# A change to a kernel

A Trainium2 kernel in raw Bass. Each change is traced through the code before it is run; then its result is given, and at the end why.

## The inputs

From the reference program:

~~~python
kernel_name = 'mk_rec_standalone_d1_rec_r8_9c35a6'
_drawn_inputs = setup_inputs
def setup_inputs(seed: int=0):
    np.random.seed(seed)
    _w = jnp.asarray
    def _rec_inputs():
        import jax
        import jax.numpy as jnp
        _rk = jax.random.key(seed)
        r_goods = -6.35064e-05 + 0.99983 * jax.random.normal(jax.random.fold_in(_rk, 1), (2048, 200, 32), jnp.float32)
        r_candidate_ad = -0.00499425 + 1.0058 * jax.random.normal(jax.random.fold_in(_rk, 2), (2048, 32), jnp.float32)
        return (r_goods, r_candidate_ad)
    r_goods, r_candidate_ad = _rec_inputs()
    def _L0_rec_setup():
        import jax, jax.numpy as jnp
        import numpy as np
        B, N, K = (1024, 200, 32)
        HID = 36
        IN_DIM = K * (K + 2)
        key = jax.random.key(seed)
        ks = jax.random.split(key, 4)
        candidate_ad = jax.random.normal(ks[0], (B, K), dtype=jnp.float32)
        goods = jax.random.normal(ks[1], (B, N, K), dtype=jnp.float32)
        W1 = jax.random.normal(ks[2], (IN_DIM, HID), dtype=jnp.float32) * (1.0 / np.sqrt(IN_DIM))
        b1 = jnp.zeros((HID,), dtype=jnp.float32)
        W2 = jax.random.normal(ks[3], (HID, 1), dtype=jnp.float32) * (1.0 / np.sqrt(HID))
        b2 = jnp.zeros((1,), dtype=jnp.float32)
        return {'candidate_ad': candidate_ad, 'goods': goods, 'W1': W1, 'b1': b1, 'W2': W2, 'b2': b2}
    _L0_rec_all = _L0_rec_setup()
    _L0_rec_in = {k: v for k, v in _L0_rec_all.items() if k in ('W1', 'b1', 'W2', 'b2')}
    del _L0_rec_all
    return {'r_goods': r_goods, 'r_candidate_ad': r_candidate_ad, 'L0_rec_W1': _L0_rec_in['W1'], 'L0_rec_b1': _L0_rec_in['b1'], 'L0_rec_W2': _L0_rec_in['W2'], 'L0_rec_b2': _L0_rec_in['b2']}
def setup_inputs(seed=0):
    import zlib
    import numpy as np
    out = dict(_drawn_inputs(seed))
    spreads = {'L0_rec_b1': (0.0, 0.352)}
    factors = {}
    for name, (base, spread) in spreads.items():
        noise = np.random.default_rng([zlib.crc32(name.encode()), seed]).standard_normal(out[name].shape)
        drawn = base * np.exp(spread * noise) if base else spread * noise
        out[name] = jnp.asarray(drawn.astype(out[name].dtype))
    for name, factor in factors.items():
        out[name] = (out[name] * factor).astype(out[name].dtype)
    return out
~~~

## The kernel

This version passes the check below.

~~~python
from contextlib import ExitStack
import concourse.bass as bass
from concourse import mybir
F32 = mybir.dt.float32
BF16 = mybir.dt.bfloat16
ALU = mybir.AluOpType
ACT = mybir.ActivationFunctionType
P = 128
B, N, K, H = 2048, 200, 32, 36
HM = 32
HX = H - HM
UNITS = B // 4
PAIR_U = 8
PAIRS = UNITS // PAIR_U
G_SLOTS = 8
A_SLOTS = 3
LAG = 3
T_MAIN = HM // 4
BANK = 512
STORE = 16
C_W1G = 0
C_W1C = C_W1G + H
C_W1X = C_W1C + HM
C_B1M = C_W1X + 64
C_B1X = C_B1M + 1
C_W2M = C_B1X + 1
C_W2X = C_W2M + 64
C_B2 = C_W2X + 128
C_M1 = C_B2 + 1
C_M2 = C_M1 + 1
C_ALL = C_M2 + 1
def build(nc, goods_t, cand_r, cand_u, w1_outer, small, pick, out_t):
    with ExitStack() as ctx:
        def sb(name, shape, dt=F32):
            return ctx.enter_context(nc.sbuf_tensor(name, shape, dt))
        def ps(name, shape):
            return ctx.enter_context(nc.psum_tensor(name, shape, F32))
        def sem(name):
            return ctx.enter_context(nc.semaphore(name))
        goods = sb("goods", [P, G_SLOTS, PAIR_U, N])
        wm = sb("wm", [P, UNITS, HM])
        wx = sb("wx", [P, UNITS // 2, 3, 16])
        act = sb("act", [P, A_SLOTS, 4, 2 * N])
        actx = sb("actx", [P, A_SLOTS, N])
        consts = sb("consts", [P, C_ALL])
        pick_sb = sb("pick_sb", [P, PAIR_U, P], BF16)
        bias = sb("bias", [P, 4, PAIRS, 2])
        biasx = sb("biasx", [P, PAIRS])
        whole = sb("whole", [P, 2, N])
        rest = sb("rest", [P, N])
        top = sb("top", [P, N], BF16)
        mid = sb("mid", [P, N], BF16)
        stack = sb("stack", [P, 2, N], BF16)
        out_stage = sb("out_stage", [P, UNITS])
        early = act[:, :, :, :].rearrange("p a r n -> p (a r n)")
        cand = early[:, 0:4 * UNITS].rearrange("p (r u) -> p r u", r=4)
        candu = early[:, 4 * UNITS:5 * UNITS]
        w1 = early[:, 5 * UNITS:5 * UNITS + (T_MAIN + 1) * K].rearrange("p (t j) -> p t j", j=K)
        w1g = consts[:, C_W1G:C_W1C]
        w1c = consts[:, C_W1C:C_W1X]
        w1x = consts[:, C_W1X:C_B1M].rearrange("p (s m) -> p s m", s=2)
        b1m = consts[:, C_B1M:C_B1X]
        b1x = consts[:, C_B1X:C_W2M]
        w2m = consts[:, C_W2M:C_W2X].rearrange("p (s m) -> p s m", s=2)
        w2x = consts[:, C_W2X:C_B2].rearrange("p (r m) -> p r m", r=4)
        b2 = consts[:, C_B2:C_M1]
        m1 = consts[:, C_M1:C_M2]
        m2 = consts[:, C_M2:C_ALL]
        z_ps = ps("z_ps", [P, 4, BANK])
        x_ps = ps("x_ps", [P, BANK])
        w_ps = ps("w_ps", [P, BANK])
        s_ps = [ps(f"s_ps{i}", [P, BANK]) for i in range(2)]
        def wb_bank(t, x):
            return z_ps[:, x, :] if t % 2 == 0 else (x_ps, w_ps, s_ps[0], s_ps[1])[x][:, :]
        def wx_block(r, x):
            out = wx[32 * r:32 * r + 32, :, 0::2, HX * r + x]
            return out.rearrange("j (p c) s -> j p s c", c=4)
        def wb_units(x):
            return wb_bank(T_MAIN, x).rearrange("j (p s c) -> j p s c", s=2, c=4)
        consts_loaded = sem("consts_loaded")
        cand_loaded = sem("cand_loaded")
        candu_loaded = sem("candu_loaded")
        w1_loaded = sem("w1_loaded")
        pick_loaded = sem("pick_loaded")
        goods_loaded = [sem(f"goods_loaded{i}") for i in range(G_SLOTS)]
        out_stored = sem("out_stored")
        wx_zeroed = sem("wx_zeroed")
        wb_made = sem("wb_made")
        wb_kept = [sem("wb_kept_act"), sem("wb_kept_dve")]
        bias_made = sem("bias_made")
        bias_kept = sem("bias_kept")
        z_done = sem("z_done")
        x_done = sem("x_done")
        act_done = sem("act_done")
        actx_done = sem("actx_done")
        w_done = sem("w_done")
        w_kept = sem("w_kept")
        part_step = sem("part_step")
        s_done = sem("s_done")
        pooled = sem("pooled")
        block = ctx.enter_context(nc.Block())
        def kept_main(t, x):
            return 2 * t + x // 2 + 1
        KEPT_ALL = 2 * T_MAIN + 8
        @block.sync
        def _(sp):
            sp.dma_start(cand[:, :, :], cand_r[:, :, :]).then_inc(cand_loaded, 16)
            sp.dma_start(candu[:, :], cand_u[:, :]).then_inc(candu_loaded, 16)
            for p in range(PAIRS):
                if p >= G_SLOTS:
                    sp.wait_ge(pooled, 4 * (p - G_SLOTS + 1))
                sp.dma_start(goods[:, p % G_SLOTS, :, :].rearrange("p u n -> p (u n)"),
                             goods_t[:, PAIR_U * N * p:PAIR_U * N * (p + 1)]
                             ).then_inc(goods_loaded[p % G_SLOTS], 16)
                q = p - G_SLOTS
                if q >= 0 and q % STORE == STORE - 1:
                    first = PAIR_U * (q + 1 - STORE)
                    sp.dma_start(out_t[:, first:first + PAIR_U * STORE],
                                 out_stage[:, first:first + PAIR_U * STORE]).then_inc(out_stored, 16)
            sp.wait_ge(pooled, 4 * PAIRS)
            first = PAIR_U * (PAIRS - STORE)
            sp.dma_start(out_t[:, first:], out_stage[:, first:]).then_inc(out_stored, 16)
            sp.wait_ge(out_stored, 16 * (PAIRS // STORE))
        @block.gpsimd
        def _(pool):
            nc.gpsimd.memset(wx[:, :, :, :], 0.0).then_inc(wx_zeroed, 1)
            pool.wait_ge(consts_loaded, 16)
            for q in range(PAIRS):
                pool.wait_ge(w_kept, q + 1)
                nc.gpsimd.tensor_scalar(top[:, :], whole[:, q % 2, :], m1, None, ALU.mult).then_inc(part_step, 1)
                pool.wait_ge(part_step, 4 * q + 1)
                nc.gpsimd.tensor_tensor(rest[:, :], whole[:, q % 2, :], top[:, :], ALU.subtract).then_inc(part_step, 1)
                pool.wait_ge(part_step, 4 * q + 2)
                nc.gpsimd.tensor_scalar(mid[:, :], rest[:, :], m2, None, ALU.mult).then_inc(part_step, 1)
                pool.wait_ge(part_step, 4 * q + 3)
                if q >= 2:
                    pool.wait_ge(s_done, 4 * (q - 1))
                nc.gpsimd.tensor_tensor(stack[:, q % 2, :], rest[:, :], mid[:, :], ALU.subtract).then_inc(part_step, 1)
        @block.tensor
        def _(pe):
            pe.wait_ge(w1_loaded, 16)
            pe.wait_ge(cand_loaded, 16)
            for t in range(T_MAIN + 1):
                for x in range(4):
                    if t >= 2:
                        pe.wait_ge(wb_kept[x % 2], kept_main(t - 2, x))
                    for c in range(4):
                        last = nc.tensor.matmul(wb_bank(t, x)[32 * c:32 * c + 32, :], w1[32 * x:32 * x + 32, t, :],
                                                cand[32 * x:32 * x + 32, c, :], start=True, stop=True)
                    last.then_inc(wb_made, 1)
            pe.wait_ge(consts_loaded, 16)
            pe.wait_ge(wb_kept[0], kept_main(T_MAIN - 1, 0))
            for c in range(4):
                src = cand[0:K, :, :].rearrange("i r (p s c) -> i c r p s", s=2, c=4)
                last = nc.tensor.matmul(x_ps[32 * c:32 * c + 32, :], w1c[0:K, :], src[:, c],
                                        start=True, stop=True)
            last.then_inc(bias_made, 1)
            pe.wait_ge(candu_loaded, 16)
            pe.wait_ge(wb_kept[1], kept_main(T_MAIN - 1, 1))
            for s in range(2):
                for c in range(4):
                    src = candu[:, :].rearrange("i (p s c) -> i s c p", s=2, c=4)
                    last = nc.tensor.matmul(w_ps[32 * c:32 * c + 32, 0:PAIRS], w1x[:, s, :], src[:, s, c],
                                            start=s == 0, stop=s == 1)
            last.then_inc(bias_made, 1)
            pe.wait_ge(wb_kept[0], KEPT_ALL)
            pe.wait_ge(wb_kept[1], KEPT_ALL)
            pe.wait_ge(pick_loaded, 16)
            def products(p):
                pe.wait_ge(goods_loaded[p % G_SLOTS], 16 * (p // G_SLOTS + 1))
                for s in range(2):
                    for r in range(4):
                        if s == 0 and p >= 1:
                            pe.wait_ge(act_done, 4 * (p - 1) + r + 1)
                        for c in range(4):
                            last = nc.tensor.matmul(z_ps[32 * c:32 * c + 32, r, N * s:N * s + N],
                                                    wm[32 * r:32 * r + 32, PAIR_U * p + 4 * s + c, :],
                                                    goods[32 * r:32 * r + 32, p % G_SLOTS, 4 * s + c, :],
                                                    start=True, stop=True)
                        if s == 1:
                            last.then_inc(z_done, 1)
            def products_x(p, s):
                if s == 0:
                    if p == 0:
                        pe.wait_ge(bias_kept, 1)
                    else:
                        pe.wait_ge(actx_done, p)
                for c in range(4):
                    left = wx[:, 4 * p + c, s:s + 2, :].rearrange("p b m -> p (b m)")
                    last = nc.tensor.matmul(x_ps[32 * c:32 * c + 32, 0:N], left,
                                            goods[:, p % G_SLOTS, 4 * s + c, :], start=s == 0, stop=s == 1)
                if s == 1:
                    last.then_inc(x_done, 1)
            def row_sums(p, step):
                if step == 0:
                    if p == 0:
                        pe.wait_ge(bias_kept, 2)
                    else:
                        pe.wait_ge(w_kept, p)
                    pe.wait_ge(act_done, 4 * p + 4)
                if step == 2:
                    pe.wait_ge(actx_done, p + 1)
                for r in range(4):
                    if step < 2:
                        left, right = w2m[:, step, :], act[:, p % A_SLOTS, r, N * step:N * step + N]
                    else:
                        left, right = w2x[:, r, :], actx[:, p % A_SLOTS, :]
                    last = nc.tensor.matmul(w_ps[32 * r:32 * r + 32, 0:N], left, right,
                                            start=step == 0, stop=step == 2)
                if step == 2:
                    last.then_inc(w_done, 1)
            def spread(q, f):
                if f == 0:
                    pe.wait_ge(part_step, 4 * q + 4)
                if 4 * q + f >= 2:
                    pe.wait_ge(pooled, 4 * q + f - 1)
                for i in range(2):
                    v = 2 * f + i
                    last = nc.tensor.matmul(s_ps[f % 2][:, N * i:N * i + N], pick_sb[:, v, :], stack[:, q % 2, :],
                                            start=True, stop=True)
                last.then_inc(s_done, 1)
            for p in range(PAIRS + LAG):
                q = p - LAG
                if p < PAIRS:
                    products(p)
                if q >= 0:
                    spread(q, 0)
                    spread(q, 1)
                if 1 <= p <= PAIRS:
                    for step in range(3):
                        row_sums(p - 1, step)
                if p < PAIRS:
                    products_x(p, 0)
                    products_x(p, 1)
                if q >= 0:
                    spread(q, 2)
                    spread(q, 3)
        @block.scalar
        def _(sc):
            sc.dma_start(w1[:, :, :], w1_outer[:, :, :]).then_inc(w1_loaded, 16)
            sc.dma_start(consts[:, :], small[:, :]).then_inc(consts_loaded, 16)
            sc.dma_start(pick_sb[:, :, :], pick[:, :, :]).then_inc(pick_loaded, 16)
            sc.wait_ge(consts_loaded, 16)
            for t in range(T_MAIN):
                for x in (0, 2):
                    sc.wait_ge(wb_made, 4 * t + x + 1)
                    h = 4 * t + x
                    nc.scalar.activation(wm[:, :, h], wb_bank(t, x), ACT.Identity,
                                         bias=w1g[:, h:h + 1]).then_inc(wb_kept[0], 1)
            sc.wait_ge(wx_zeroed, 1)
            for x in (0, 2):
                sc.wait_ge(wb_made, 4 * T_MAIN + x + 1)
                for r in range(4):
                    rows = slice(32 * r, 32 * r + 32)
                    nc.scalar.activation(wx_block(r, x), wb_units(x)[rows], ACT.Identity,
                                         bias=w1g[rows, HM + x:HM + x + 1]).then_inc(wb_kept[0], 1)
            sc.wait_ge(bias_kept, 2)
            for p in range(PAIRS):
                if p >= A_SLOTS:
                    sc.wait_ge(w_done, p - A_SLOTS + 1)
                for r in range(4):
                    sc.wait_ge(z_done, 4 * p + r + 1)
                    for s in range(2):
                        last = nc.scalar.activation(act[:, p % A_SLOTS, r, N * s:N * s + N],
                                                    z_ps[:, r, N * s:N * s + N], ACT.Sigmoid,
                                                    bias=bias[:, r, p, s:s + 1])
                    last.then_inc(act_done, 1)
                sc.wait_ge(x_done, p + 1)
                nc.scalar.activation(actx[:, p % A_SLOTS, :], x_ps[:, 0:N], ACT.Sigmoid,
                                     bias=biasx[:, p:p + 1]).then_inc(actx_done, 1)
        @block.vector
        def _(dve):
            dve.wait_ge(consts_loaded, 16)
            for t in range(T_MAIN):
                for x in (1, 3):
                    dve.wait_ge(wb_made, 4 * t + x + 1)
                    h = 4 * t + x
                    nc.vector.tensor_scalar(wm[:, :, h], wb_bank(t, x), w1g[:, h:h + 1], None,
                                            ALU.add).then_inc(wb_kept[1], 1)
            dve.wait_ge(wx_zeroed, 1)
            for x in (1, 3):
                dve.wait_ge(wb_made, 4 * T_MAIN + x + 1)
                for r in range(4):
                    rows = slice(32 * r, 32 * r + 32)
                    nc.vector.tensor_scalar(wx_block(r, x), wb_units(x)[rows],
                                            w1g[rows, HM + x:HM + x + 1], None, ALU.add).then_inc(wb_kept[1], 1)
            dve.wait_ge(bias_made, 1)
            nc.vector.tensor_scalar(bias[:, :, :, :].rearrange("p r q s -> p (r q s)"), x_ps[:, :], b1m, None,
                                    ALU.add).then_inc(bias_kept, 1)
            dve.wait_ge(bias_made, 2)
            nc.vector.tensor_scalar(biasx[:, :], w_ps[:, 0:PAIRS], b1x, None, ALU.add).then_inc(bias_kept, 1)
            def keep(p):
                dve.wait_ge(w_done, p + 1)
                if p >= 2:
                    dve.wait_ge(part_step, 4 * (p - 2) + 2)
                nc.vector.tensor_scalar(whole[:, p % 2, :], w_ps[:, 0:N], b2, None, ALU.add).then_inc(w_kept, 1)
            def pool_units(q, f):
                dve.wait_ge(s_done, 4 * q + f + 1)
                for i in range(2):
                    v = 2 * f + i
                    u = PAIR_U * q + v
                    last = nc.vector.tensor_tensor_reduce(
                        goods[:, q % G_SLOTS, v, :], s_ps[f % 2][:, N * i:N * i + N], goods[:, q % G_SLOTS, v, :],
                        1.0, 0.0, ALU.mult, ALU.add, out_stage[:, u:u + 1])
                last.then_inc(pooled, 1)
            for p in range(PAIRS + LAG):
                q = p - LAG
                if q >= 0:
                    pool_units(q, 0)
                    pool_units(q, 1)
                if 1 <= p <= PAIRS:
                    keep(p - 1)
                if q >= 0:
                    pool_units(q, 2)
                    pool_units(q, 3)
def kernel(r_goods, r_candidate_ad, L0_rec_W1, L0_rec_b1, L0_rec_W2, L0_rec_b2):
    import numpy as np
    import concourse.bacc as bacc
    from concourse.bass_utils import run_bass_kernel_spmd
    f32 = np.float32
    w1 = np.asarray(L0_rec_W1)
    b1 = np.asarray(L0_rec_b1)
    w2 = np.asarray(L0_rec_W2)[:, 0]
    w1_cand, w1_goods, w1_out = w1[:K], w1[K:2 * K], w1[2 * K:].reshape(K, K, H)
    goods = np.asarray(r_goods).reshape(UNITS, 4, N, K)
    goods_t = np.ascontiguousarray(goods.transpose(1, 3, 0, 2)).reshape(P, UNITS * N)
    by_unit = np.asarray(r_candidate_ad).reshape(UNITS, 4, K).transpose(1, 2, 0)
    cand_u = np.ascontiguousarray(by_unit).reshape(P, UNITS)
    cand_r = np.ascontiguousarray(np.tile(by_unit.transpose(1, 0, 2), (4, 1, 1)))
    w1_outer = np.ascontiguousarray(
        w1_out.reshape(K, K, T_MAIN + 1, 4).transpose(3, 0, 2, 1)).reshape(P, T_MAIN + 1, K)
    small = np.zeros((P, C_ALL), f32)
    small[:, C_W1G:C_W1C] = np.tile(w1_goods, (4, 1))
    small[:, C_W1C:C_W1X] = np.tile(w1_cand[:, :HM], (4, 1))
    w1x = np.zeros((4, K, 2, 2, 4, HX), f32)
    w2m = np.zeros((4, HM, 2, 32), f32)
    w2x = np.zeros((4, 2, 4, HX, 4, 32), f32)
    masks = np.zeros((4, 32, 2), f32)
    pick = np.zeros((4, 32, PAIR_U, 4, 32), mybir.dt.np(BF16))
    for r in range(4):
        for s in range(2):
            w1x[r, :, s, s, r, :] = w1_cand[:, HM:]
            for c in range(4):
                v = 4 * s + c
                w2m[c, :, s, 3 * v:3 * v + 3] = w2[:HM, None]
                w2x[c, s, r, :, r, 3 * v:3 * v + 3] = w2[HM:, None]
                pick[r, 3 * v:3 * v + 3, v, r, :] = 1.0
                masks[r, 3 * v + 1:3 * v + 3, 0] = 1.0
                masks[r, 3 * v + 2, 1] = 1.0
    small[:, C_W1X:C_B1M] = w1x.reshape(P, 64)
    small[:, C_B1M] = np.tile(b1[:HM], 4)
    small[:, C_B1X] = np.tile(b1[HM:], 32)
    small[:, C_W2M:C_W2X] = w2m.reshape(P, 64)
    small[:, C_W2X:C_B2] = w2x.reshape(P, 128)
    small[:, C_B2] = np.asarray(L0_rec_b2)[0]
    small[:, C_M1:C_ALL] = masks.reshape(P, 2)
    nc = bacc.Bacc("TRN2", target_bir_lowering=False, num_devices=1)
    arrays, args = {}, []
    for name, a in (("goods_t", goods_t), ("cand_r", cand_r), ("cand_u", cand_u), ("w1_outer", w1_outer),
                    ("small", small), ("pick", pick.reshape(P, PAIR_U, P))):
        arrays[name] = a
        args.append(nc.dram_tensor(name, a.shape, mybir.dt.from_np(a.dtype), kind="ExternalInput").ap())
    out_t = nc.dram_tensor("out_t", (P, UNITS), F32, kind="ExternalOutput").ap()
    build(nc, *args, out_t)
    r = run_bass_kernel_spmd(nc, [arrays], core_ids=[0])
    got = np.asarray(r.results[0]["out_t"]).reshape(4, K, UNITS).transpose(2, 0, 1)
    return np.ascontiguousarray(got.reshape(B, K))
~~~

## The check

Each version is built for the chip and then run in the instruction-level simulator with its race detector on. The run must end, and the outputs must be finite and agree with the reference within bounds. A version can fail by a data race, a semaphore race, a deadlock, NaN or inf, wrong values, a read of memory that it has not written, or a refusal by the build. The simulator fills memory that was never written with NaN and refuses most reads of bytes that still belong to an earlier tile.

## Change 1, to the kernel above

~~~diff
--- before.py
+++ after.py
@@ -12,12 +12,15 @@
 UNITS = B // 4
 PAIR_U = 8
 PAIRS = UNITS // PAIR_U
-G_SLOTS = 8
+G_SLOTS = 7
 A_SLOTS = 3
 LAG = 3
 T_MAIN = HM // 4
 BANK = 512
 STORE = 16
+WX_CHUNK = 8
+WX_AHEAD = 2
+RUN = 16
 C_W1G = 0
 C_W1C = C_W1G + H
 C_W1X = C_W1C + HM
@@ -38,7 +41,9 @@
         def sem(name):
             return ctx.enter_context(nc.semaphore(name))
         goods = sb("goods", [P, G_SLOTS, PAIR_U, N])
-        wm = sb("wm", [P, UNITS, HM])
+        wm = sb("wm", [P, UNITS // RUN, HM, RUN])
+        wxd = sb("wxd", [P, UNITS // 2, 2, HX])
+        warm = sb("warm", [P, 1])
         wx = sb("wx", [P, UNITS // 2, 3, 16])
         act = sb("act", [P, A_SLOTS, 4, 2 * N])
         actx = sb("actx", [P, A_SLOTS, N])
@@ -70,13 +75,17 @@
         x_ps = ps("x_ps", [P, BANK])
         w_ps = ps("w_ps", [P, BANK])
         s_ps = [ps(f"s_ps{i}", [P, BANK]) for i in range(2)]
-        def wb_bank(t, x):
-            return z_ps[:, x, :] if t % 2 == 0 else (x_ps, w_ps, s_ps[0], s_ps[1])[x][:, :]
-        def wx_block(r, x):
-            out = wx[32 * r:32 * r + 32, :, 0::2, HX * r + x]
-            return out.rearrange("j (p c) s -> j p s c", c=4)
+        def wb_bank(i, x):
+            return z_ps[:, x, :] if i % 2 == 0 else (x_ps, w_ps, s_ps[0], s_ps[1])[x][:, :]
+        STEPS = [T_MAIN] + list(range(T_MAIN))
+        def wxd_units(x):
+            return wxd[:, :, :, x].rearrange("j (p c) s -> j p s c", c=4)
         def wb_units(x):
-            return wb_bank(T_MAIN, x).rearrange("j (p s c) -> j p s c", s=2, c=4)
+            return wb_bank(0, x).rearrange("j (p s c) -> j p s c", s=2, c=4)
+        def wm_units(h):
+            return wm[:, :, h, :]
+        def wb_runs(i, x):
+            return wb_bank(i, x).rearrange("j (a b) -> j a b", b=RUN)
         consts_loaded = sem("consts_loaded")
         cand_loaded = sem("cand_loaded")
         candu_loaded = sem("candu_loaded")
@@ -84,7 +93,8 @@
         pick_loaded = sem("pick_loaded")
         goods_loaded = [sem(f"goods_loaded{i}") for i in range(G_SLOTS)]
         out_stored = sem("out_stored")
-        wx_zeroed = sem("wx_zeroed")
+        warm_set = sem("warm_set")
+        wx_step = sem("wx_step")
         wb_made = sem("wb_made")
         wb_kept = [sem("wb_kept_act"), sem("wb_kept_dve")]
         bias_made = sem("bias_made")
@@ -99,13 +109,17 @@
         s_done = sem("s_done")
         pooled = sem("pooled")
         block = ctx.enter_context(nc.Block())
-        def kept_main(t, x):
-            return 2 * t + x // 2 + 1
-        KEPT_ALL = 2 * T_MAIN + 8
+        def kept(i, x):
+            return 2 * i + x // 2 + 1
+        KEPT_ALL = 2 * (T_MAIN + 1)
+        def laid_out(k):
+            return 1 + 4 * (k + 1)
         @block.sync
         def _(sp):
             sp.dma_start(cand[:, :, :], cand_r[:, :, :]).then_inc(cand_loaded, 16)
             sp.dma_start(candu[:, :], cand_u[:, :]).then_inc(candu_loaded, 16)
+            sp.wait_ge(w1_loaded, 16)
+            sp.wait_ge(consts_loaded, 16)
             for p in range(PAIRS):
                 if p >= G_SLOTS:
                     sp.wait_ge(pooled, 4 * (p - G_SLOTS + 1))
@@ -123,7 +137,18 @@
             sp.wait_ge(out_stored, 16 * (PAIRS // STORE))
         @block.gpsimd
         def _(pool):
-            nc.gpsimd.memset(wx[:, :, :, :], 0.0).then_inc(wx_zeroed, 1)
+            nc.gpsimd.memset(wx[:, :, :, :], 0.0).then_inc(wx_step, 1)
+            def lay_out(k):
+                of = slice(4 * WX_CHUNK * k, 4 * WX_CHUNK * (k + 1))
+                for r in range(4):
+                    rows = slice(32 * r, 32 * r + 32)
+                    nc.gpsimd.tensor_copy(wx[rows, of, 0::2, HX * r:HX * r + HX], wxd[rows, of, :, :]).then_inc(wx_step, 1)
+                    pool.wait_ge(wx_step, 4 * k + r + 2)
+            pool.wait_ge(wx_step, 1)
+            pool.wait_ge(wb_kept[0], kept(0, 2))
+            pool.wait_ge(wb_kept[1], kept(0, 3))
+            for k in range(WX_AHEAD):
+                lay_out(k)
             pool.wait_ge(consts_loaded, 16)
             for q in range(PAIRS):
                 pool.wait_ge(w_kept, q + 1)
@@ -136,36 +161,43 @@
                 if q >= 2:
                     pool.wait_ge(s_done, 4 * (q - 1))
                 nc.gpsimd.tensor_tensor(stack[:, q % 2, :], rest[:, :], mid[:, :], ALU.subtract).then_inc(part_step, 1)
+                k = q // WX_CHUNK + WX_AHEAD
+                if q % WX_CHUNK == 0 and k < PAIRS // WX_CHUNK:
+                    pool.wait_ge(part_step, 4 * q + 4)
+                    lay_out(k)
         @block.tensor
         def _(pe):
             pe.wait_ge(w1_loaded, 16)
             pe.wait_ge(cand_loaded, 16)
-            for t in range(T_MAIN + 1):
+            def step(i):
                 for x in range(4):
-                    if t >= 2:
-                        pe.wait_ge(wb_kept[x % 2], kept_main(t - 2, x))
+                    if i == 1 and x < 2:
+                        pe.wait_ge(bias_kept, x + 1)
+                    if i >= 2:
+                        pe.wait_ge(wb_kept[x % 2], kept(i - 2, x))
                     for c in range(4):
-                        last = nc.tensor.matmul(wb_bank(t, x)[32 * c:32 * c + 32, :], w1[32 * x:32 * x + 32, t, :],
+                        last = nc.tensor.matmul(wb_bank(i, x)[32 * c:32 * c + 32, :],
+                                                w1[32 * x:32 * x + 32, STEPS[i], :],
                                                 cand[32 * x:32 * x + 32, c, :], start=True, stop=True)
                     last.then_inc(wb_made, 1)
+            step(0)
             pe.wait_ge(consts_loaded, 16)
-            pe.wait_ge(wb_kept[0], kept_main(T_MAIN - 1, 0))
             for c in range(4):
                 src = cand[0:K, :, :].rearrange("i r (p s c) -> i c r p s", s=2, c=4)
                 last = nc.tensor.matmul(x_ps[32 * c:32 * c + 32, :], w1c[0:K, :], src[:, c],
                                         start=True, stop=True)
             last.then_inc(bias_made, 1)
             pe.wait_ge(candu_loaded, 16)
-            pe.wait_ge(wb_kept[1], kept_main(T_MAIN - 1, 1))
             for s in range(2):
                 for c in range(4):
                     src = candu[:, :].rearrange("i (p s c) -> i s c p", s=2, c=4)
                     last = nc.tensor.matmul(w_ps[32 * c:32 * c + 32, 0:PAIRS], w1x[:, s, :], src[:, s, c],
                                             start=s == 0, stop=s == 1)
             last.then_inc(bias_made, 1)
+            for i in range(1, T_MAIN + 1):
+                step(i)
             pe.wait_ge(wb_kept[0], KEPT_ALL)
             pe.wait_ge(wb_kept[1], KEPT_ALL)
-            pe.wait_ge(pick_loaded, 16)
             def products(p):
                 pe.wait_ge(goods_loaded[p % G_SLOTS], 16 * (p // G_SLOTS + 1))
                 for s in range(2):
@@ -173,17 +205,18 @@
                         if s == 0 and p >= 1:
                             pe.wait_ge(act_done, 4 * (p - 1) + r + 1)
                         for c in range(4):
+                            u = PAIR_U * p + 4 * s + c
                             last = nc.tensor.matmul(z_ps[32 * c:32 * c + 32, r, N * s:N * s + N],
-                                                    wm[32 * r:32 * r + 32, PAIR_U * p + 4 * s + c, :],
+                                                    wm[32 * r:32 * r + 32, u // RUN, :, u % RUN],
                                                     goods[32 * r:32 * r + 32, p % G_SLOTS, 4 * s + c, :],
                                                     start=True, stop=True)
                         if s == 1:
                             last.then_inc(z_done, 1)
             def products_x(p, s):
                 if s == 0:
-                    if p == 0:
-                        pe.wait_ge(bias_kept, 1)
-                    else:
+                    if p % WX_CHUNK == 0:
+                        pe.wait_ge(wx_step, laid_out(p // WX_CHUNK))
+                    if p >= 1:
                         pe.wait_ge(actx_done, p)
                 for c in range(4):
                     left = wx[:, 4 * p + c, s:s + 2, :].rearrange("p b m -> p (b m)")
@@ -193,9 +226,7 @@
                     last.then_inc(x_done, 1)
             def row_sums(p, step):
                 if step == 0:
-                    if p == 0:
-                        pe.wait_ge(bias_kept, 2)
-                    else:
+                    if p >= 1:
                         pe.wait_ge(w_kept, p)
                     pe.wait_ge(act_done, 4 * p + 4)
                 if step == 2:
@@ -210,6 +241,8 @@
                 if step == 2:
                     last.then_inc(w_done, 1)
             def spread(q, f):
+                if q == 0 and f == 0:
+                    pe.wait_ge(pick_loaded, 16)
                 if f == 0:
                     pe.wait_ge(part_step, 4 * q + 4)
                 if 4 * q + f >= 2:
@@ -240,20 +273,15 @@
             sc.dma_start(w1[:, :, :], w1_outer[:, :, :]).then_inc(w1_loaded, 16)
             sc.dma_start(consts[:, :], small[:, :]).then_inc(consts_loaded, 16)
             sc.dma_start(pick_sb[:, :, :], pick[:, :, :]).then_inc(pick_loaded, 16)
+            sc.wait_ge(warm_set, 1)
+            nc.scalar.activation(warm[:, :], warm[:, :], ACT.Sigmoid)
             sc.wait_ge(consts_loaded, 16)
-            for t in range(T_MAIN):
+            for i, t in enumerate(STEPS):
                 for x in (0, 2):
-                    sc.wait_ge(wb_made, 4 * t + x + 1)
+                    sc.wait_ge(wb_made, 4 * i + x + 1)
                     h = 4 * t + x
-                    nc.scalar.activation(wm[:, :, h], wb_bank(t, x), ACT.Identity,
-                                         bias=w1g[:, h:h + 1]).then_inc(wb_kept[0], 1)
-            sc.wait_ge(wx_zeroed, 1)
-            for x in (0, 2):
-                sc.wait_ge(wb_made, 4 * T_MAIN + x + 1)
-                for r in range(4):
-                    rows = slice(32 * r, 32 * r + 32)
-                    nc.scalar.activation(wx_block(r, x), wb_units(x)[rows], ACT.Identity,
-                                         bias=w1g[rows, HM + x:HM + x + 1]).then_inc(wb_kept[0], 1)
+                    out, src = (wxd_units(x), wb_units(x)) if i == 0 else (wm_units(h), wb_runs(i, x))
+                    nc.scalar.activation(out, src, ACT.Identity, bias=w1g[:, h:h + 1]).then_inc(wb_kept[0], 1)
             sc.wait_ge(bias_kept, 2)
             for p in range(PAIRS):
                 if p >= A_SLOTS:
@@ -270,25 +298,20 @@
                                      bias=biasx[:, p:p + 1]).then_inc(actx_done, 1)
         @block.vector
         def _(dve):
+            nc.vector.memset(warm[:, :], 0.0).then_inc(warm_set, 1)
             dve.wait_ge(consts_loaded, 16)
-            for t in range(T_MAIN):
+            for i, t in enumerate(STEPS):
                 for x in (1, 3):
-                    dve.wait_ge(wb_made, 4 * t + x + 1)
+                    dve.wait_ge(wb_made, 4 * i + x + 1)
                     h = 4 * t + x
-                    nc.vector.tensor_scalar(wm[:, :, h], wb_bank(t, x), w1g[:, h:h + 1], None,
-                                            ALU.add).then_inc(wb_kept[1], 1)
-            dve.wait_ge(wx_zeroed, 1)
-            for x in (1, 3):
-                dve.wait_ge(wb_made, 4 * T_MAIN + x + 1)
-                for r in range(4):
-                    rows = slice(32 * r, 32 * r + 32)
-                    nc.vector.tensor_scalar(wx_block(r, x), wb_units(x)[rows],
-                                            w1g[rows, HM + x:HM + x + 1], None, ALU.add).then_inc(wb_kept[1], 1)
-            dve.wait_ge(bias_made, 1)
-            nc.vector.tensor_scalar(bias[:, :, :, :].rearrange("p r q s -> p (r q s)"), x_ps[:, :], b1m, None,
-                                    ALU.add).then_inc(bias_kept, 1)
-            dve.wait_ge(bias_made, 2)
-            nc.vector.tensor_scalar(biasx[:, :], w_ps[:, 0:PAIRS], b1x, None, ALU.add).then_inc(bias_kept, 1)
+                    out, src = (wxd_units(x), wb_units(x)) if i == 0 else (wm_units(h), wb_runs(i, x))
+                    nc.vector.tensor_scalar(out, src, w1g[:, h:h + 1], None, ALU.add).then_inc(wb_kept[1], 1)
+                if i == 0:
+                    dve.wait_ge(bias_made, 1)
+                    nc.vector.tensor_scalar(bias[:, :, :, :].rearrange("p r q s -> p (r q s)"), x_ps[:, :], b1m,
+                                            None, ALU.add).then_inc(bias_kept, 1)
+                    dve.wait_ge(bias_made, 2)
+                    nc.vector.tensor_scalar(biasx[:, :], w_ps[:, 0:PAIRS], b1x, None, ALU.add).then_inc(bias_kept, 1)
             def keep(p):
                 dve.wait_ge(w_done, p + 1)
                 if p >= 2:
~~~

### Trace

1. The hunks, in order.
- Constants: `G_SLOTS` goes from 8 to 7; `WX_CHUNK=8`, `WX_AHEAD=2` and `RUN=16` are new.
- SBUF: `wm` becomes `[P, 32, HM, 16]`; `wxd [P,256,2,4]` and `warm [P,1]` are added.
- Views: `wb_bank` is indexed by step position; `STEPS=[8,0..7]`; `wxd_units`, `wm_units` and `wb_runs` are new.
- Semaphores: `wx_zeroed` goes; `warm_set` and `wx_step` come; `KEPT_ALL` is 18.
- SP: two waits before the goods loads.
- Pool: `lay_out(k)` copies `wxd` into `wx`.
- PE: step 0, then both bias products, then steps 1 to 8; strided `wm` operand; changed waits in `products_x`, `row_sums` and `spread`.
- ACT and DVE: warm-up, one instruction per step and x, bias reads moved after step 0.

2. Space. Goods loses one slot, 8*200*4 = 6400 bytes. `wxd` adds 256*2*4*4 = 8192 and `warm` adds 4, possibly padded. Full total: goods 44800, wm 65536, wx 49152, wxd 8192, act 19200, actx 2400, consts 1316, pick 2048, bias 2048, biasx 256, whole 1600, rest 800, top and mid 800, stack 800, out_stage 2048, warm 4: 201000. The Trainium skill, "SBUF — State Buffer", gives about 208 KiB usable, 212992 bytes. It fits with more than 11 KiB over.

3. Goods ring of 7. The load of pair 7 goes to slot 0 after `pooled >= 4*(7-7+1)=4`, when pair 0's four pooling groups are done. Pair 0's PE reads precede its `spread`, which precedes those groups. PE waits `goods_loaded[0] >= 32` for pair 7, and one DMA per slot is in flight.
Can it deadlock? `products(p)` needs pair p-7 pooled; by then PE has issued spreads through pair p-4. No.
Stores: q=p-7 runs to 56, so q = 15, 31, 47 store in the loop, each after `pooled >= 4*(q+1)`. The last store makes four, and 64 is what `16 * (PAIRS // STORE)` asks.

4. SP's new waits on `w1_loaded` and `consts_loaded` are met by ACT-queue DMAs issued before any ACT wait. `cand` and `candu` are issued earlier on SP. No cycle.

5. PE step order and banks. `step(0)` uses t=8 and writes z_ps banks 0..3. The bias products write `x_ps` and `w_ps`, untouched so far. Step 1 uses x_ps, w_ps, s_ps0, s_ps1. Question: does step 1 overwrite bias sums before DVE reads them? `if i == 1 and x < 2: pe.wait_ge(bias_kept, x + 1)` gives 1 for x_ps and 2 for w_ps, incremented by DVE in that order. The s_ps banks have no earlier user.
Step 2 on z bank x waits `kept(0,x)`: 1,1,2,2 for x=0..3, each on its engine's semaphore. ACT gives two increments per step (x=0,2) and DVE two (x=1,3). Middle: step 5, x=2 waits wb_kept[0] >= 2*3+2 = 8, the eighth ACT copy, i=3 x=2, the last reader of that odd bank. Last: step 8 waits on step 6.
After it both reach 18 = 2*9 = `KEPT_ALL`, so z, x, w and s banks are free for the main loop.

6. Deadlock in the prologue? DVE does i=0 x=1, x=3 (wb_made 2 and 4), then waits bias_made 1 and 2. PE issues both bias products after step 0 with no DVE wait between, only `consts_loaded` and `candu_loaded`. DVE then raises bias_kept, and PE enters step 1. ACT at i=1 waits wb_made 5, which follows. No cycle.
The readers sit on separate banks: ACT on x=0,2, DVE on 1,3. While DVE reads x_ps, PE may write w_ps, another bank; while DVE reads biasx from w_ps, PE may write x_ps for step 1 x=0, already read. ACT then reads x_ps only after wb_made 5. No bank collision.

7. Values of `wxd`. At i=0, h = 32+x, so `w1g[:, h:h+1]` equals the old `HM + x` column, and `w1[..., STEPS[0], :]` is t=8. `wxd_units(x)` is `[P,64,2,4]`, matched with `wb_units(x)` = bank column 8p+4s+c. Target: entry 4p+c, half s, column x. Each [128,...] operand has three free dimensions, as the earlier form had, and starts at partition 0. Four x values fill every byte of `wxd`.

8. `lay_out`. `of` is 32 entries, 32k to 32k+31, eight pairs of four. Destination `wx[rows, of, 0::2, 4r:4r+4]` is `[32,32,2,4]`; source has the same shape. s=0 lands in block 0 and s=1 in block 2, at columns 4r+x, as the old `wx_block` wrote. Both operands are SBUF, so the Pool engine may read them.
Who writes before it? `wb_kept[0] >= 2` and `wb_kept[1] >= 2` cover the i=0 copies, since "PSUM — Partial Sum Buffer" gives strict FIFO to ScalarE and VectorE queues. The memset is awaited by `wx_step >= 1`.

9. `wx_step` counts. Memset gives 1. Copy r of chunk k makes 4k+r+2, and Pool waits for exactly that before the next. `laid_out(0)`=5, `laid_out(1)`=9, `laid_out(7)`=33 are the values after r=3. One engine increments it, one increment in flight at a time, so no wait can be met by another increment. The GpSimd rule about cores not ordering each other is respected by these waits.

10. Does lay_out arrive in time, or deadlock? k=0,1 before the loop; q=0 lays 2, q=8 lays 3, q=40 lays 7; q=48 gives k=8, excluded. Chunk 2 is needed at p=16. It follows Pool q=0, which needs `w_kept 1` from row_sums(0) at p=1. Chunk 7, needed at p=56, follows q=40, whose sums are issued at p=41. The added `part_step >= 4q+4` is reached by the stack op just issued. Chunk 0 depends only on prologue values that PE produces before `products_x(0,0)` blocks. No cycle.
Chunks are written while PE reads other ones: entries 64..95 against 0..31, disjoint bytes. Every entry is written once after the memset, before its first read.

11. `wm`. Unit u sits at `[u//16, h, u%16]`. `wb_runs` splits column u as (a b) with b=16, so a=u//16 and b=u%16. u=0 gives (0,0), u=300 gives (18,12), u=511 gives (31,15), in bounds of 32 runs. The matmul operand is 32 partitions by 32 columns of step 16, dim 0 a plain row step. For i>=1, h=4(i-1)+x covers 0..31, all written before `KEPT_ALL`.

12. Removed waits. `products_x(0)` and `row_sums(0)` lose bias_kept, but step 1 already waited for 1 and 2, and `KEPT_ALL` covers the later step-7 copies. `pick_loaded` moves to `spread(0,0)`, the first reader of `pick_sb`. ACT still waits `bias_kept >= 2` before its sigmoids.

13. The overlay in `act`. w1, cand and candu are read through step 8. ACT's first write into `act` waits `z_done >= 1`, set by a PE matmul after all of those; TensorE matmuls complete in program order.

14. `warm`. DVE memset writes it, `warm_set >= 1` orders ACT, which runs Sigmoid in place; nobody reads it later. It omits `bias`; could that be refused? ScalarE's page allows an immediate bias, so the operand form is legal. How the builder fills the default is not printed, a small remaining doubt.

15. Python names. `def step(i)` is later rebound by `for step in range(3)` in the same function, but all nine calls precede the rebinding, and `row_sums` has its own parameter. This closes.

16. Weighing. No fault was found. The riskiest new access is PE's read of `wx` in `products_x` while Pool fills later chunks; `pe.wait_ge(wx_step, laid_out(p // WX_CHUNK))` with the serialized copies closes it. The forecast is a pass.

Verdict before the run: it passes the check (chance of passing: 92 in 100).

### Result

The version passed the check. It also gave the right result on a Trainium2 chip.

## Why change 1 passed

A near version failed with a data race:

~~~text
RaceCondition: Serialization hazard (Pool instruction with Q7 core 0 reading SBUF partitions 32-47 then Pool instruction with Q7 core 2 reading SBUF partitions 32-47): the earlier instruction is Pool instruction #11 and engine Pool is only synchronized with Pool instructions through #9 when the current instruction issues; two Q7 cores both reading, or both writing, the same 16 SBUF partitions at the same time can corrupt data and hang the Pool engine (seen on trn2 hardware). Make the Pool engine wait for the earlier instruction's completion before it issues the current one.
Earlier instruction:
[cut]
~~~

From that version to this one:

~~~diff
--- before.py
+++ after.py
@@ -144,4 +144,5 @@
                     rows = slice(32 * r, 32 * r + 32)
                     nc.gpsimd.tensor_copy(wx[rows, of, 0::2, HX * r:HX * r + HX], wxd[rows, of, :, :]).then_inc(wx_step, 1)
+                    pool.wait_ge(wx_step, 4 * k + r + 2)
             pool.wait_ge(wx_step, 1)
             pool.wait_ge(wb_kept[0], kept(0, 2))
@@ -163,4 +164,5 @@
                 k = q // WX_CHUNK + WX_AHEAD
                 if q % WX_CHUNK == 0 and k < PAIRS // WX_CHUNK:
+                    pool.wait_ge(part_step, 4 * q + 4)
                     lay_out(k)
         @block.tensor
~~~

The place most likely to break is `lay_out` on the Pool queue. Its four copies take `rows = slice(32 * r, 32 * r + 32)`, so each is a 32-partition instruction starting at a different partition. As the message below shows, Q7 cores are counted from the operand's start partition: the copy at r=0 puts core 2 on no partition, while an instruction starting at 0 over all 128 puts core 2 on 32-47, and the copy at r=1 puts core 0 there. Pool instructions in a row are not a barrier between cores, which the GPSIMD page states.

Two added lines keep this right. `pool.wait_ge(wx_step, 4 * k + r + 2)` makes each copy complete before the next Pool instruction issues. `pool.wait_ge(part_step, 4 * q + 4)` makes the full-width `stack` subtraction complete before `lay_out(k)` in the loop.

The near version lacks both. Its message names core 0 on partitions 32-47 in Pool instruction #11, then core 2 on the same partitions, with Pool synchronized only through #9. Core 0 on 32-47 means a copy at r=1, and core 2 on 32-47 means a full-width instruction; the first full-width instruction after the prologue copies is the `top` operation of the main loop, which the first wait now separates from them. The message is cut before naming the pair. The rule itself comes from the message.

The trace in hindsight. The forecast was right. Steps 8 to 10 decided it: the counts 4k+r+2 and `laid_out` of 5, 9 and 33 recount correctly. Step 9 credits the waits with keeping the "GpSimd rule about cores not ordering each other", which is the right kind of cause, but it never maps cores to partitions from the start partition. Step 10 treats `part_step >= 4q+4` only as reachable and misses that it separates the full-width `stack` operation from the first copy.



The result settles the doubt of step 14 about the missing `bias` in the warm-up activation: the build took it.

To carry over. When Pool instructions with different start partitions follow one another, map each Q7 core from the operand's own start and check that a completion wait stands between any two that put different cores on the same 16 partitions, including the full-width ones before and after.
